# A change to a kernel

A Trainium2 kernel in raw Bass. Each change is traced through the code before it is run; then its result is given, and at the end why.

## The inputs

From the reference program:

~~~python
kernel_name = 'mk_early_fusion_d4_tok_img256_r4_555438'
~~~

The reference program's inputs, by name, type and shape:

~~~text
x: float32 [4, 1, 128, 512]
txt: float32 [4, 512, 64]
L0_tok_W: float32 [64, 64]
L0_tok_b: float32 [64]
L0_tok_pos_embed: float32 [1, 1024, 64]
L0_attn_Wq: float32 [64, 64]
L0_attn_bq: float32 [64]
L0_attn_Wk: float32 [64, 64]
L0_attn_bk: float32 [64]
L0_attn_Wv: float32 [64, 64]
L0_attn_bv: float32 [64]
L0_ffn_Wr: float32 [64, 8]
L0_ffn_br: float32 [8]
L0_ffn_W1: float32 [8, 64, 128]
L0_ffn_b1: float32 [8, 128]
L0_ffn_W2: float32 [8, 128, 64]
L0_ffn_b2: float32 [8, 64]
L0_ffn_gamma: float32 [64]
L0_ffn_beta: float32 [64]
L1_attn_w_qkv: float32 [192, 64]
L1_attn_b_qkv: float32 [192]
L1_attn_w_proj: float32 [64, 64]
L1_attn_b_proj: float32 [64]
L1_ffn_route_id: int32 [64]
L1_ffn_Wi: float32 [128, 64]
L1_ffn_bi: float32 [128]
L1_ffn_Wr: float32 [2, 16, 128, 128]
L1_ffn_br: float32 [2, 16, 128]
L1_ffn_Ws: float32 [2, 1, 128, 128]
L1_ffn_bs: float32 [2, 1, 128]
L1_ffn_Wo: float32 [64, 128]
L1_ffn_bo: float32 [64]
L2_attn_W: float32 [64, 64]
L2_attn_b: float32 [64]
L2_ffn_router_w: float32 [32, 64]
L2_ffn_router_b: float32 [32]
L2_ffn_W1: float32 [32, 64, 16]
L2_ffn_b1: float32 [32, 16]
L2_ffn_W2: float32 [32, 16, 64]
L2_ffn_b2: float32 [32, 64]
L3_attn_ln_gamma: float32 [64]
L3_attn_ln_beta: float32 [64]
L3_attn_Wq: float32 [64, 64]
L3_attn_bq: float32 [64]
L3_attn_Wk: float32 [64, 64]
L3_attn_bk: float32 [64]
L3_attn_Wv: float32 [64, 64]
L3_attn_bv: float32 [64]
L3_attn_Wpos: float32 [64, 64]
L3_attn_u_bias: float32 [4, 16]
L3_attn_v_bias: float32 [4, 16]
L3_attn_Wout: float32 [64, 64]
L3_attn_bout: float32 [64]
L3_ffn_ln1_w: float32 [64]
L3_ffn_ln2_w: float32 [64]
L3_ffn_wq: float32 [64, 64]
L3_ffn_wk: float32 [32, 64]
L3_ffn_wv: float32 [32, 64]
L3_ffn_wo: float32 [64, 64]
L3_ffn_router_w: float32 [8, 64]
L3_ffn_w1: float32 [8, 170, 64]
L3_ffn_w2: float32 [8, 64, 170]
L3_ffn_w3: float32 [8, 170, 64]
~~~

## The kernel

This version passes the check below. Parts that the changes do not touch are left out, as marked.

~~~python
import concourse.bass as bass
from concourse import mybir
from contextlib import ExitStack
import numpy as np
F32 = mybir.dt.float32
I32 = mybir.dt.int32
F32R = mybir.dt.float32r
BF16 = mybir.dt.bfloat16
ALU = mybir.AluOpType
ACT = mybir.ActivationFunctionType
AX = mybir.AxisListType
B, D, P = 4, 64, 128
NP_, NT = 1024, 512
S = NP_ + NT
T = S // P
TP = NP_ // P
NB = S // 512
E0, F0 = 8, 128
E1, HID1, GRP = 16, 128, 96
NG = S // GRP
GPB = 4
E2, H2 = 32, 16
C2 = E2 * H2 // P
HEADS, DH = 4, 16
E3, HC3 = 8, 85
TOPK = 64
CHUNKS, PER_CHUNK = 16, 16
CAND_OPS = 3 * CHUNKS
BIG = float(2.0 ** 100)
NEG = -4e30
LN_EPS, RMS_EPS = 1e-5, 1e-6
CAP0 = float(-(-(B * S * 5 // 4) // E0))
ENGINES = 4
SIGNALS = {
    "embed": {"pool_step": 1, "rstd_ready": 2, "xt_copied": 3, "emb_psum": 1, "xt_psum": 3, "q_psum": 3, "k_psum": 3,
        "v_psum": 2, "vec_step": 13, "var_ready": 2, "normed": 1},
    "attn0": {"probs_ready": 12, "pt_by_act": 24, "scores_ready": 12, "pt_psum": 36, "ctx_ready": 12,
        "max_ready": 12, "pt_by_vec": 12, "vec_step": 12, "ctx_copied": 12},
    "mean0": {"rstd_ready": 2, "mean_psum": 1, "logit_psum": 1, "vec_step": 12, "var_ready": 2, "normed": 1,
        "mean_ready": 1},
    "route0": {"exp_out": 3, "vec_step": 33, "exp_in": 3},
    "moe0": {"rstd_ready": 4, "xt_copied": 3, "hid_ready": 6, "xt_psum": 3, "hid_psum": 6, "out_psum": 2,
        "vec_step": 43, "var_ready": 4, "normed": 1, "weights_ready": 1},
    "qkv1": {"weights_spread": 4, "rstd_ready": 2, "xt_copied": 3, "high_ready": 12, "xt_psum": 3, "stack_psum": 12,
        "v_psum": 2, "vec_step": 12, "var_ready": 2, "normed": 1, "low_ready": 12},
    "attn1": {"probs_ready": 24, "pt_by_act": 48, "scores_ready": 24, "pt_psum": 72, "ctx_ready": 24,
        "max_ready": 24, "pt_by_vec": 24, "vec_step": 24, "ctx_copied": 24},
    "moe1": {"rstd_ready": 2, "xt_copied": 6, "hid_ready": 3, "expert_ready": 8, "xt_psum": 6, "proj_psum": 2,
        "hid_psum": 3, "expert_psum": 8, "out_psum": 2, "bias_ready": 1, "vec_step": 15, "var_ready": 2, "normed": 1},
    "sim2": {"pool_step": 1, "rstd_ready": 3, "xt_copied": 6, "xt_psum": 6, "v_psum": 2, "vec_step": 16,
        "var_ready": 3, "normed": 2},
    "attn2": {"row_copied": 12, "probs_ready": 12, "pt_by_act": 36, "scores_ready": 12, "unsure_summed": 12,
        "pt_psum": 36, "ctx_ready": 12, "cand_step": 576, "vec_step": 264, "unsure_ready": 12, "sparse_ready": 12,
        "ctx_copied": 12},
    "moe2": {"rstd_ready": 2, "xt_copied": 6, "hid_ready": 12, "xt_psum": 6, "logit_psum": 1, "hid_psum": 12,
        "out_psum": 2, "vec_step": 18, "var_ready": 2, "normed": 2},
    "rel3a": {"pool_step": 7, "upper_cleared": 1, "rstd_ready": 4, "rot_used": 6, "xt_copied": 3, "qv_ready": 6,
        "content_ready": 6, "xt_psum": 3, "v_psum": 2, "q_psum": 6, "k_psum": 6, "rot_psum": 6, "vec_step": 27,
        "bias_ready": 1, "var_ready": 4, "normed": 1, "v_copied": 1, "k_copied": 6, "rot_ready": 6},
    "attn3a": {"queries_alone": 24, "probs_ready": 24, "pt_by_act": 48, "scores_ready": 24, "side_ready": 24,
        "pt_psum": 72, "ctx_ready": 24, "vec_step": 48, "side_read": 24, "max_ready": 24, "pt_by_vec": 24,
        "ctx_copied": 24},
    "rel3b": {"pool_step": 6, "rot_used": 6, "qv_ready": 6, "content_ready": 6, "q_psum": 6, "k_psum": 6,
        "rot_psum": 6, "k_copied": 6, "rot_ready": 6},
    "attn3b": {"queries_alone": 24, "probs_ready": 24, "pt_by_act": 48, "scores_ready": 24, "side_ready": 24,
        "pt_psum": 72, "ctx_ready": 24, "vec_step": 48, "side_read": 24, "max_ready": 24, "pt_by_vec": 24,
        "ctx_copied": 24},
    "rope4": {"rstd_ready": 4, "xt_copied": 6, "xt_psum": 6, "proj_psum": 2, "qkv_psum": 3, "turned_ready": 3,
        "high_ready": 3, "low_ready": 3, "spread_ready": 3, "stack_psum": 18, "stack_by_act": 9, "stack_by_vec": 9, "rows_cleared": 4,
        "vec_step": 24, "var_ready": 4, "normed": 1},
    "attn4": {"part_ready": 64, "part_read": 64, "shift_ready": 3, "shift_psum": 3, "shift_by_act": 6, "shift_by_vec": 6,
# ... lines 72 to 77 left out
def const_layout():
    return [
        ("ident", P, P), ("mask_low", P, P), ("mask_line", P, P + 1),
        ("mean", P, P), ("half", P, 2 * T), ("iota8", P, 8), ("iota32", P, 32),
        ("tok_w", 65, D), ("pos", P, TP * D),
# ... lines 83 to 95 left out
CONST_AT = {}
# ... lines 97 to 100 left out
CONST_COLS = _at
EXPERT_AT = CONST_AT["w1_4"][1]
SETUP_AT = CONST_AT["rope_c"][1]
class Ledger:
    def __init__(self, nc, ctx):
        self.nc, self.seen = nc, {}
        names = ["phase_left", "res_free"] + sorted({n for p in SIGNALS.values() for n in p})
        self.sems = {n: ctx.enter_context(nc.semaphore(n)) for n in names}
        self.pass_ended, self.pass_opened, self.turn = (ctx.enter_context(nc.semaphore(n))
                                                        for n in ("pass_ended", "pass_opened", "turn"))
    def phases(self, phase):
        return [p for p in PLAN if phase in p][0]
    def before(self, phase, name):
        phases = self.phases(phase)
        return sum(SIGNALS[p].get(name, 0) for p in phases[:phases.index(phase)])
    def ended(self, phase):
        return (self.phases(phase).index(phase) + 1) * ENGINES
    def end_pass(self, eng, passes):
        eng.drain().then_inc(self.pass_ended, 1)
        if eng is self.nc.gpsimd:
            eng.wait_ge(self.pass_ended, passes * (ENGINES + 1))
            eng.sem_inc(self.turn, 1)
            nums = sorted(s.num for s in self.sems.values())
            assert nums == list(range(nums[0], nums[0] + len(nums)))
            eng.sem_clear(range(nums[0], nums[0] + len(nums)))
            eng.drain().then_inc(self.pass_opened, 1)
        else:
            eng.wait_ge(self.pass_opened, passes)
            eng.sem_inc(self.turn, 1)
class Phase:
    def __init__(self, ledger, name):
        self.led, self.name, self.mine = ledger, name, {}
    def mark(self, name):
        self.mine[name] = self.mine.get(name, 0) + 1
        seen = self.led.seen.setdefault(self.name, {})
        seen[name] = seen.get(name, 0) + 1
        return self.led.sems[name], 1
    def after(self, name, k):
        return self.led.sems[name], self.led.before(self.name, name) + k
    def own(self, name):
        return self.after(name, self.mine[name])
    def leave(self, eng):
        eng.drain().then_inc(self.led.sems["phase_left"], 1)
        eng.wait_ge(self.led.sems["phase_left"], self.led.ended(self.name))
PLAN = [
    ["embed", "attn0", "mean0"],
# ... lines 147 to 150 left out
def units_of(kind):
    heads = {"attn0": [0], "attn1": [0, 1], "attn2": [0], "attn3a": [0, 1], "attn3b": [2, 3]}[kind]
    return [(h, q) for h in heads for q in range(T)]
def build(nc, consts, patches, txt, route, w_route, pe_low, pe_up, out):
    with ExitStack() as ctx:
        def sb(name, shape, dt=F32):
            return ctx.enter_context(nc.sbuf_tensor(name, shape, dt))
        cst = sb("cst", [P, EXPERT_AT])
        with nc.sbuf_tensor("experts_in", [P, SETUP_AT - EXPERT_AT], F32) as experts_in:
# ... lines 160 to 170 left out
        with nc.sbuf_tensor("qlo", [P, 2, S], F32) as qlo, nc.sbuf_tensor("qup", [P, 2, S], F32) as qup:
# ... lines 172 to 187 left out
        negmax = sb("negmax", [P, 48])
        rowsum = sb("rowsum", [P, 48])
        qz = sb("qz", [P, HEADS, 2, P])
        rinv = sb("rinv", [P, 48])
        lg0 = sb("lg0", [P, B, E0])
        r0 = sb("r0", [P, 8, B, E0])
        r0s = sb("r0s", [P, 8, B])
        oh0 = sb("oh0", [P, B, 2 * E0])
        wt0 = sb("wt0", [P, B, 2 * E0])
        ohb = sb("ohb", [P, 2 * E0])
        wtb = sb("wtb", [P, 2 * E0])
        mean_t = sb("mean_t", [P, P])
        w1s = sb("w1s", [P, 2, F0])
        w2s = sb("w2s", [P, 2, D])
        b2s = sb("b2s", [P, 2, D])
        bias1 = sb("bias1", [P, 2, NG])
        bias3 = sb("bias3", [80, HEADS])
        lg = sb("lg", [P, 5, T * E3])
        wt4 = sb("wt4", [P, T, E3])
        route_sb = sb("route_sb", [1, B * NG], I32)
        ps = ctx.enter_context(nc.psum_tensor("ps", [P, 8, 512], F32))
        xp = qup[0:65, 0, 0:NP_]
        txt_in = qup[:, 1, 0:(T - TP) * D].rearrange("p (t d) -> p t d", d=D)
        prob = big[:, 0:2 * S].rearrange("p (s n) -> p s n", s=2)
        pt = big[:, 2 * S:4 * S].rearrange("p (s g n) -> p s g n", s=2, g=NB)
        hid = big[:, :].rearrange("p (c n) -> p c n", c=4)
        xt2 = qup[:, 0, :]
# ... lines 215 to 234 left out
        def K(name):
            rows, at, cols = CONST_AT[name]
            return cst[0:rows, at:at + cols]
        def W(name):
            _, at, cols = CONST_AT[name]
            return cst[:, at:at + cols]
        STACK_BANKS = (0, 1, 2, 3, 7)
        ident = K("ident")
# ... lines 243 to 253 left out
        def dsem(name):
            return ctx.enter_context(nc.semaphore(name))
# ... lines 256 to 262 left out
        CONST_DMAS = 16 * 8
        def chain(ph, eng):
            def link(ins):
                ins.then_inc(*ph.mark("vec_step"))
                eng.wait_ge(*ph.own("vec_step"))
            return link
        def pool_chain(ph, pool):
            def link(ins):
                ins.then_inc(*ph.mark("pool_step"))
                pool.wait_ge(*ph.own("pool_step"))
            return link
        def bc(ap, shape):
            return ap.unsqueeze(2).to_broadcast(shape)
        def per_token(ap):
            return ap.unsqueeze(1).to_broadcast([P, T, D])
        def norm_vec(ph, dve, src, dst, n, centre=True, eps=LN_EPS):
            done = [0, 0]
            tiles_of = [slice(0, T // 2), slice(T // 2, T)]
            def in_turn(step):
                for k, t in enumerate(tiles_of):
                    if done[k]:
                        dve.wait_ge(*ph.after("vec_step", done[k]))
                    step(t).then_inc(*ph.mark("vec_step"))
                    done[k] = ph.mine["vec_step"]
            def each(ap, t):
                return bc(ap[:, t], [P, T // 2, D])
# ... lines 289 to 305 left out
        def norm_pool(ph, pool, n):
            for k, t in enumerate((slice(0, T // 2), slice(T // 2, T))):
                pool.wait_ge(*ph.after("var_ready", 2 * n - 1 + k))
                nc.gpsimd.tensor_tensor(st[:, 4, t], st[:, 3, t], K("half")[:, t], ALU.pow).then_inc(*ph.mark("rstd_ready"))
                pool.wait_ge(*ph.own("rstd_ready"))
        def clear_upper(ph, pool):
            nc.gpsimd.memset(qlo[D:P, :, :], 0.0).then_inc(*ph.mark("pool_step"))
            pool.wait_ge(*ph.own("pool_step"))
        def ready_vec(ph, dve, name="normed"):
            nc.vector.tensor_copy(st[:, 15, 0:1], st[:, 4, 0:1]).then_inc(*ph.mark(name))
        def keep_clock(bank, n):
            for _ in range(n):
                nc.tensor.matmul(ps[:, bank, :], ident, K("pos"), start=True, stop=True)
        def transpose_pe(ph, src, banks, width=D):
            for t in range(T):
                ins = nc.tensor.transpose(ps[0:width, banks[t // 4], (t % 4) * P:(t % 4 + 1) * P], src[:, t, :], ident)
                if t % 4 == 3:
                    ins.then_inc(*ph.mark("xt_psum"))
        def transpose_act(ph, act, dst, banks, n0=0, width=D):
            for j in range(NB):
                act.wait_ge(*ph.after("xt_psum", n0 + j + 1))
                nc.scalar.copy(dst[0:width, 512 * j:512 * (j + 1)], ps[0:width, banks[j], :]).then_inc(*ph.mark("xt_copied"))
        def rows_pe(ph, w, src, banks, name, n=D):
            for t in range(T):
                ins = nc.tensor.matmul(ps[:, banks[t // 6], (t % 6) * n:(t % 6 + 1) * n], src[:, t * P:(t + 1) * P], w,
                                       start=True, stop=True)
                if t % 6 == 5:
                    ins.then_inc(*ph.mark(name))
        def rows_bank(banks, i, n=D):
            return ps[:, banks[i], 0:6 * n].rearrange("p (t d) -> p t d", d=n)
# ... lines 336 to 347 left out
        def qkv_act(ph, act):
            transpose_act(ph, act, xt, [0, 1, 2])
            for j in range(NB):
                act.wait_ge(*ph.after("k_psum", j + 1))
                nc.scalar.copy(kt[0:D, 512 * j:512 * (j + 1)], ps[0:D, (6 + j) % 8, :])
        def qkv_vec(ph, dve, scale):
            for j in range(NB):
                dve.wait_ge(*ph.after("q_psum", j + 1))
                nc.vector.tensor_scalar(qt[0:D, 512 * j:512 * (j + 1)], ps[0:D, 3 + j, :], scale, None, ALU.mult)
            for i in range(2):
                dve.wait_ge(*ph.after("v_psum", i + 1))
                nc.vector.tensor_copy(v[:, 6 * i:6 * i + 6, :], rows_bank([1, 2], i))
        def stack_blocks():
            return [(hd, j, w) for hd in range(2) for j in range(NB) for w in range(2)]
        def stack_pool(ph, pool):
            for w, name in enumerate(("q1", "k1")):
                for hd in range(2):
                    nc.gpsimd.tensor_copy(spread[:, w, hd, :, :],
                                          W(name)[:, 32 * hd:32 * hd + 32].unsqueeze(1).to_broadcast([P, 4, 32]))\
                        .then_inc(*ph.mark("weights_spread"))
                    pool.wait_ge(*ph.own("weights_spread"))
# ... lines 369 to 381 left out
        def stack_act(ph, act):
            transpose_act(ph, act, xt, [0, 1, 2])
            for i, (hd, j, w) in enumerate(stack_blocks()):
                act.wait_ge(*ph.after("stack_psum", i + 1))
                nc.scalar.activation((q_stack, k_stack)[w][:, hd, 512 * j:512 * (j + 1)].bitcast(F32R), ps[:, 3 + i % 5, :],
                                     ACT.Identity, scale=(float(32 ** -0.5), 1.0)[w]).then_inc(*ph.mark("high_ready"))
        def stack_vec(ph, dve):
            for i, (hd, j, w) in enumerate(stack_blocks()):
                dve.wait_ge(*ph.after("high_ready", i + 1))
                for a, b in (((64, 128),), ((32, 64), (96, 128)))[w]:
                    part = (q_stack, k_stack)[w][a:b, hd, 512 * j:512 * (j + 1)]
                    ins = nc.vector.scalar_tensor_tensor(part.bitcast(F32R), ps[a:b, 3 + i % 5, :],
                                                         (float(32 ** -0.5), 1.0)[w], part, ALU.mult, ALU.subtract)
                ins.then_inc(*ph.mark("low_ready"))
            for i in range(2):
                dve.wait_ge(*ph.after("v_psum", i + 1))
                nc.vector.tensor_copy(v[:, 6 * i:6 * i + 6, :], rows_bank([1, 2], i))
        def tiles(kind, q):
            return T
        def groups(kind, q):
            return -(-tiles(kind, q) // 4)
        def before_groups(kind, u):
            return sum(groups(kind, q) for _, q in units_of(kind)[:u])
        def slot_of(kind, u):
            return 0 if kind == "attn2" else u % 2
        def early(kind):
            return kind in ("attn0", "attn1")
        def copier(kind, g):
            return "pt_by_vec" if kind != "attn2" and g == 1 else "pt_by_act"
        def copied(kind, u, g):
            name = copier(kind, g)
            last = sum(copier(kind, i) == name for i in range(g + 1))
            return name, last + sum(copier(kind, i) == name for _, q in units_of(kind)[:u] for i in range(groups(kind, q)))
        def context_of(kind, hd):
            w, at = {"attn0": (D, 0), "attn1": (32, 32 * hd), "attn2": (D, 0)}.get(
                kind, (DH, DH * hd))
            return ps[:, 7, 448 + at:448 + at + w]
        def alone(kind):
            return kind.startswith("attn3")
        def head_rows(kind, hd):
            return (2, slice(64, 80)) if kind.startswith("attn3") else (hd, slice(32 * hd, 32 * hd + 32))
        def attn_pool(ph, pool, kind):
            link = pool_chain(ph, pool)
            for u, (hd, q) in enumerate(units_of(kind)):
                slot, rows = head_rows(kind, hd)
                if u >= 2:
                    pool.wait_ge(*ph.after("side_ready" if kind.startswith("attn3") else "scores_ready", u - 1))
                src = qlo[rows, hd % 2, :] if kind.startswith("attn3") else qt[rows, :]
                nc.gpsimd.tensor_copy(qz[rows, slot, u % 2, :], src[:, q * P:(q + 1) * P]).then_inc(*ph.mark("queries_alone"))
                pool.wait_ge(*ph.own("queries_alone"))
        def attn_pe(ph, pe, kind):
            units = units_of(kind)
            def scores(u, j):
                hd, q = units[u]
                if u >= len(units) or 4 * j >= tiles(kind, q):
                    return
                if j == 0 and u >= 2:
                    pe.wait_ge(*ph.after("row_copied" if kind == "attn2" else "probs_ready", u - 1))
                bank = ps[:, 3 * (u % 2) + j, :]
                lo, hi = 4 * j, min(4 * j + 4, tiles(kind, q))
                qs = slice(q * P, (q + 1) * P)
                if kind.startswith("attn3"):
                    s = hd % 2
                    cut = min(max(q, lo), hi)
                    parts = [(lo, cut, qlo, klo), (cut, hi, qup, kup)]
                    parts = [(a, b, qq, kk) for a, b, qq, kk in parts if a < b]
                    for a, b, qq, kk in parts:
                        ins = nc.tensor.matmul(bank[:, (a - lo) * P:(b - lo) * P], qq[:, s, qs], kk[:, s, a * P:b * P],
                                               start=True, stop=True)
                elif kind == "attn1":
                    ins = nc.tensor.matmul(bank, q_stack[:, hd, qs].bitcast(F32R), k_stack[:, hd, lo * P:hi * P].bitcast(F32R),
                                           start=True, stop=True)
                else:
                    qq = qt[:, qs]
                    if alone(kind):
                        pe.wait_ge(*ph.after("queries_alone", u + 1))
                        qq = qz[:, hd, u % 2, :]
                    ins = nc.tensor.matmul(bank[:, 0:(hi - lo) * P], qq, kt[:, lo * P:hi * P], start=True, stop=True)
                if hi == tiles(kind, q):
                    ins.then_inc(*ph.mark("scores_ready"))
            def side(u):
                hd, q = units[u]
                s = hd % 2
                if u >= 2:
                    pe.wait_ge(*ph.after("ctx_copied", u - 1))
                qs = slice(q * P, (q + 1) * P)
                n = min(P + 1, S - q * P)
                nc.tensor.matmul(ps[:, 7, 0:P], qlo[:, s, qs], klo[:, s, qs], start=True, stop=True)
                pe.wait_ge(*ph.after("queries_alone", u + 1))
                nc.tensor.matmul(ps[:, 7, P:P + n], qz[:, 2, u % 2, :], klo[:, s, q * P:q * P + n], start=True, stop=True)\
                    .then_inc(*ph.mark("side_ready"))
            def turn(u, g):
                if g == 0:
                    pe.wait_ge(*ph.after("probs_ready", u + 1))
                if g > 0:
                    pe.wait_ge(*ph.after(*copied(kind, u, g - 1)))
                elif u > 0:
                    pe.wait_ge(*ph.after(*copied(kind, u - 1, groups(kind, units[u - 1][1]) - 1)))
                n = min(4, tiles(kind, units[u][1]) - 4 * g)
                for i in range(n):
                    ins = nc.tensor.transpose(ps[:, 6, i * P:(i + 1) * P], prob[:, slot_of(kind, u), (4 * g + i) * P:(4 * g + i + 1) * P],
                                              ident)
                ins.then_inc(*ph.mark("pt_psum"))
            def context(u, g):
                hd, q = units[u]
                pe.wait_ge(*ph.after(*copied(kind, u, g)))
                if g == 0:
                    if u > 0:
                        pe.wait_ge(*ph.after("ctx_copied", u))
                    if kind.startswith("attn3") and u + 1 < len(units):
                        pe.wait_ge(*ph.after("side_read", u + 2))
                n = tiles(kind, q)
                for i in range(4 * g, min(4 * g + 4, n)):
                    ins = nc.tensor.matmul(ps[:, 7, 448:448 + D], pt[:, slot_of(kind, u), g, (i % 4) * P:(i % 4 + 1) * P],
                                           v[:, i, :], start=(i == 0), stop=(i == n - 1))
                if g == groups(kind, q) - 1:
                    ins.then_inc(*ph.mark("ctx_ready"))
            for u in (0, 1):
                for j in range(NB):
                    scores(u, j)
            if kind.startswith("attn3"):
                side(0)
            for u in range(len(units)):
                more = groups(kind, units[u][1])
                ahead = u + 2 < len(units)
                if kind == "attn2":
                    for j in range(NB if ahead else 0):
                        scores(u + 2, j)
                    ahead = False
                    pe.wait_ge(*ph.after("unsure_ready", u + 1))
                    nc.tensor.matmul(ps[:, 7, 0:1], K("mean"), unsure, start=True, stop=True).then_inc(*ph.mark("unsure_summed"))
                turn(u, 0)
                if ahead:
                    scores(u + 2, 0)
                if kind.startswith("attn3") and u + 1 < len(units):
                    if u == 0:
                        pe.wait_ge(*ph.after("side_read", 1))
                    else:
                        pe.wait_ge(*ph.after("ctx_copied", u))
                    side(u + 1)
                if more > 1:
                    turn(u, 1)
                context(u, 0)
                if ahead:
                    scores(u + 2, 1)
                if more > 2:
                    turn(u, 2)
                if more > 1:
                    context(u, 1)
                if ahead:
                    scores(u + 2, 2)
                if more > 2:
                    context(u, 2)
        def copy_group(ph, eng, kind, u, g, copy):
            q = units_of(kind)[u][1]
            n = min(4, tiles(kind, q) - 4 * g) * P
            eng.wait_ge(*ph.after("pt_psum", before_groups(kind, u) + g + 1))
            if u >= 2 or (u == 1 and kind == "attn2"):
                eng.wait_ge(*ph.after("ctx_ready", u if kind == "attn2" else u - 1))
            copy(pt[:, slot_of(kind, u), g, 0:n], ps[:, 6, 0:n]).then_inc(*ph.mark(copier(kind, g)))
        def attn_act(ph, act, kind):
            units = units_of(kind)
            def exps(u):
                q = units[u][1]
                n = tiles(kind, q) * P
                if kind == "attn2":
                    act.wait_ge(*ph.after("sparse_ready", u + 1))
                    src, bias = sparse, 0.0
                else:
                    act.wait_ge(*ph.after("max_ready", u + 1))
                    src = ps[:, 3 * (u % 2):3 * (u % 2) + NB, :].rearrange("p b n -> p (b n)")[:, 0:n]
                    bias = negmax[:, u:u + 1]
                if kind == "attn2" and u >= 1:
                    act.wait_ge(*ph.after("pt_psum", before_groups(kind, u)))
                elif u >= 2:
                    act.wait_ge(*ph.after("pt_psum", before_groups(kind, u - 1)))
                nc.scalar.activation(prob[:, slot_of(kind, u), 0:n], src, ACT.Exp, bias=bias,
                                     accum_out=rowsum[:, u:u + 1]).then_inc(*ph.mark("probs_ready"))
            def copy_row(u):
                act.wait_ge(*ph.after("scores_ready", u + 1))
                if u >= 2:
                    act.wait_ge(*ph.after("sparse_ready", u - 1))
                nc.scalar.copy(row_copy[u % 2], ps[:, 3 * (u % 2):3 * (u % 2) + NB, :].rearrange("p b n -> p (b n)"))\
                    .then_inc(*ph.mark("row_copied"))
            if kind == "attn2":
                copy_row(0)
                copy_row(1)
            else:
                exps(0)
            for u in range(len(units)):
                if kind == "attn2":
                    if u + 2 < len(units):
                        copy_row(u + 2)
                    exps(u)
                for g in range(groups(kind, units[u][1])):
                    if copier(kind, g) == "pt_by_act":
                        copy_group(ph, act, kind, u, g, nc.scalar.copy)
                    if g == 0 and u + 1 < len(units) and kind != "attn2" and not kind.startswith("attn3"):
                        exps(u + 1)
                if u + 1 < len(units) and kind.startswith("attn3"):
                    exps(u + 1)
        def attn_vec(ph, dve, kind, dest):
# ... lines 584 to 599 left out
            def place_side(u):
                hd, q = units[u]
                flat = ps[:, 3 * (u % 2):3 * (u % 2) + NB, :].rearrange("p b n -> p (b n)")
                dve.wait_ge(*ph.after("scores_ready", u + 1))
                dve.wait_ge(*ph.after("side_ready", u + 1))
                m = min(P + 1, S - q * P)
                link(nc.vector.copy_predicated(flat[:, q * P:(q + 1) * P], K("mask_low").bitcast(I32), ps[:, 7, 0:P]))
                ins = nc.vector.copy_predicated(flat[:, q * P:q * P + m], K("mask_line")[:, 0:m].bitcast(I32),
                                                ps[:, 7, P:P + m])
                ins.then_inc(*ph.mark("side_read"))
                dve.wait_ge(*ph.own("side_read"))
            def maxima(u):
                hd, q = units[u]
                n = tiles(kind, q) * P
                flat = ps[:, 3 * (u % 2):3 * (u % 2) + NB, :].rearrange("p b n -> p (b n)")
                if kind != "attn2":
                    dve.wait_ge(*ph.after("scores_ready", u + 1))
                if kind == "attn2":
                    row, cand_c = row_copy[u % 2], cand[u % 2].rearrange("p (c k) -> p c k", c=CHUNKS)
                    ahead = u + 1 < len(units)
                    def beside(step):
                        if ahead and step == 4:
                            dve.wait_ge(*ph.after("row_copied", u + 2))
                        if ahead and step >= 4:
                            for i in range(4 * (step - 4), 4 * (step - 3)):
                                candidates(u + 1, i)
                    src = cand[u % 2]
                    for r in range(TOPK // 8):
                        nc.vector.max(top8[:, r, :], src).then_inc(*ph.mark("vec_step"))
                        k = ph.mine["vec_step"]
                        beside(2 * r)
                        dve.wait_ge(*ph.after("vec_step", k))
                        nc.vector.match_replace(cand_left, top8[:, r, :], src, -4.0).then_inc(*ph.mark("vec_step"))
                        k = ph.mine["vec_step"]
                        beside(2 * r + 1)
                        dve.wait_ge(*ph.after("vec_step", k))
                        src = cand_left
                    link(nc.vector.max(top8[:, TOPK // 8, :], src))
                    last = top8[:, TOPK // 8 - 1, 7:8]
                    if u >= 1:
                        dve.wait_ge(*ph.after("probs_ready", u))
                    link(nc.vector.tensor_reduce(limit, cand_c[:, :, PER_CHUNK - 1], AX.X, ALU.max))
                    link(nc.vector.tensor_tensor(limit, limit, top8[:, TOPK // 8, 0:1], ALU.max))
                    nc.vector.tensor_tensor(unsure, limit, last, ALU.is_ge).then_inc(*ph.mark("unsure_ready"))
                    link(nc.vector.scalar_tensor_tensor(sparse, row, last, row, ALU.is_ge, ALU.mult))
                    dve.wait_ge(*ph.after("unsure_summed", u + 1))
                    link(nc.vector.tensor_scalar(unsure_any, ps[0:1, 7, 0:1], 0.0, None, ALU.is_gt))
                    any_row = dve.value_load(unsure_any, min_val=0, max_val=1)
                    with dve.If(any_row > 0):
                        src = row
                        for r in range(TOPK // 8):
                            nc.vector.max(top8[:, r, :], src)
                            dve.drain()
                            nc.vector.match_replace(sparse, top8[:, r, :], src, -4.0)
                            dve.drain()
                            src = sparse
                        nc.vector.scalar_tensor_tensor(sparse, sparse, -3.0, row, ALU.is_lt, ALU.mult)
                        dve.drain()
                    nc.vector.tensor_copy(limit, last).then_inc(*ph.mark("sparse_ready"))
                    return
                nc.vector.tensor_reduce(negmax[:, u:u + 1], flat[:, 0:n], AX.X, ALU.max, negate=True)\
                    .then_inc(*ph.mark("max_ready"))
            if kind == "attn2":
                dve.wait_ge(*ph.after("row_copied", 1))
                for i in range(CAND_OPS):
                    candidates(0, i)
                dve.wait_ge(*ph.own("cand_step"))
            if kind.startswith("attn3"):
                place_side(0)
            maxima(0)
            if early(kind):
                maxima(1)
            for u in range(len(units)):
                hd, q = units[u]
                if u + 1 < len(units):
                    if kind.startswith("attn3"):
                        place_side(u + 1)
                    elif not early(kind):
                        maxima(u + 1)
                for g in range(groups(kind, q)):
                    if copier(kind, g) == "pt_by_vec":
                        copy_group(ph, dve, kind, u, g, nc.vector.tensor_copy)
                if u + 1 < len(units) and kind.startswith("attn3"):
                    maxima(u + 1)
                if u + 2 < len(units) and early(kind):
                    maxima(u + 2)
                dve.wait_ge(*ph.after("probs_ready", u + 1))
                link(nc.vector.reciprocal(rinv[:, u:u + 1], rowsum[:, u:u + 1]))
                dve.wait_ge(*ph.after("ctx_ready", u + 1))
                dest(u, hd, q, context_of(kind, hd), rinv[:, u:u + 1]).then_inc(*ph.mark("ctx_copied"))
        def q4(e):
            return (q_stack, q_more)[e // 2][:, e % 2, :]
        def k4(g):
            return k_stack[:, g, :]
        def parts4(jb):
            return [(hd, 4 * jb + i, lo, min(lo + 8, 4 * jb + i + 1))
                    for i in range(4) for hd in range(HEADS) for lo in range(0, 4 * jb + i + 1, 8)]
        def parts_before(jb):
            return sum(len(parts4(i)) for i in range(jb))
        def steps4(jb):
            return 4 * (jb + 1)
        def cross_before(jb):
            return sum(HEADS * steps4(i) for i in range(jb))
        def reach(jb, kt):
            return max(0, kt - 4 * jb) * P
# ... lines 705 to 721 left out
            def shifts(jb):
                pe.wait_ge(*ph.after("shift_ready", jb + 1))
                if jb >= 2:
                    pe.wait_ge(*ph.after("ctx_written", jb - 1))
                for i in range(4):
                    ins = nc.tensor.matmul(ps[:, 4, i * P:(i + 1) * P], shift[:, i, :], ident, start=True, stop=True)
                ins.then_inc(*ph.mark("shift_psum"))
# ... lines 729 to 745 left out
            def weigh(jb, kt):
                n = cross_before(jb) + HEADS * kt
                off = reach(jb, kt)
                if kt == 0 and jb >= 1:
                    pe.wait_ge(*ph.after("sums_copied", jb))
                pe.wait_ge(*ph.after("cross_done", n + HEADS))
                for hd in range(HEADS):
                    ins = nc.tensor.matmul(ps[32 * hd:32 * hd + 32, 7, off:512], v4[:, kt, hd // 2, :],
                                           weight[:, (n + hd) % 8, off:512], start=(kt == 0), stop=(kt == steps4(jb) - 1))
                if kt == steps4(jb) - 1:
                    ins.then_inc(*ph.mark("sums_ready"))
            def turn_back(jb):
                pe.wait_ge(*ph.after("sums_copied", jb + 1))
                if jb >= 1:
                    pe.wait_ge(*ph.after("ctx_written", jb))
                if jb + 1 < NB:
                    pe.wait_ge(*ph.after("shift_by_act", 2 * (jb + 2)))
                    pe.wait_ge(*ph.after("shift_by_vec", 2 * (jb + 2)))
                for i in range(4):
                    ins = nc.tensor.transpose(ps[:, 4, i * P:(i + 1) * P], sums[:, i * P:(i + 1) * P], ident)
                ins.then_inc(*ph.mark("turn_psum"))
# ... lines 767 to 786 left out
            def shift_rows(jb):
                act.wait_ge(*ph.after("shift_psum", jb + 1))
                for hd in (0, 1):
                    nc.scalar.copy(q4(hd)[64:66, 512 * jb:512 * (jb + 1)].bitcast(F32R), ps[32 * hd:32 * hd + 2, 4, :])\
                        .then_inc(*ph.mark("shift_by_act"))
# ... lines 792 to 806 left out
        def causal_vec(ph, dve):
            link = chain(ph, dve)
            def give(jb):
                dve.wait_ge(*ph.after("turn_psum", jb + 1))
                out4 = ps[:, 4, :].rearrange("p (t e d) -> p t e d", t=4, e=HEADS)
                scale = rinv[:, 0:16].rearrange("p (t e) -> p t e", e=HEADS)
                link(nc.vector.reciprocal(scale, out4[:, :, :, DH]))
                nc.vector.tensor_tensor(ctxt[:, 4 * jb:4 * jb + 4, :].rearrange("p t (e d) -> p t e d", e=HEADS),
                                        out4[:, :, :, 0:DH], scale.unsqueeze(3).to_broadcast([P, 4, HEADS, DH]), ALU.mult)\
                    .then_inc(*ph.mark("ctx_written"))
# ... lines 817 to 840 left out
        def add_to_h(u, hd, q, o, r):
            return nc.vector.scalar_tensor_tensor(h[:, q, :], o, r, h[:, q, :], ALU.mult, ALU.add)
        def to_ctxt(w):
            def put(u, hd, q, o, r):
                return nc.vector.tensor_scalar(ctxt[:, q, w * hd:w * hd + w], o, r, None, ALU.mult)
            return put
        def top2_onehots(link, src, oh1, oh2, tmp, m, iota, shape):
            for oh, s in ((oh1, src), (oh2, tmp)):
                link(nc.vector.tensor_reduce(m, s, AX.X, ALU.max))
                link(nc.vector.tensor_tensor(oh, s, bc(m, shape), ALU.is_equal))
                link(nc.vector.tensor_tensor(oh, oh, iota, ALU.mult))
                link(nc.vector.tensor_reduce(m, oh, AX.X, ALU.max))
                link(nc.vector.tensor_tensor(oh, oh, bc(m, shape), ALU.is_equal))
                if oh is oh1 and oh2 is not None:
                    link(nc.vector.scalar_tensor_tensor(tmp, oh, -BIG, src, ALU.mult, ALU.add))
                if oh2 is None:
                    return
# ... lines 858 to 870 left out
            def load_tokens(b):
                sp.dma_start(xp, patches[bass.ds(b, 1), :, :].rearrange("a p n -> (a p) n")).then_inc(patches_in, 16)
                sp.dma_start(txt_in, txt[bass.ds(b, 1), :, :].rearrange("a (t p) d -> (a p) t d", p=P)).then_inc(patches_in, 16)
            def load_experts(b):
                for g in range(NG):
                    e = sp.value_load(route_sb[0:1, bass.ds(b * NG + g, 1)], min_val=0, max_val=E1 - 1)
                    for layer in range(2):
                        sp.dma_start(rw[:, layer, g, :], w_route[layer, bass.ds(e, 1), :, :].rearrange("a p n -> (a p) n"))\
                            .then_inc(weights_in, 16)
# ... lines 880 to 892 left out
            def store_row(b):
                sp.wait_ge(led.sems["phase_left"], led.ended("moe4"))
                sp.dma_start(out[bass.ds(b, 1), :, :].rearrange("a (t p) d -> (a p) t d", p=P), res[:, :, :])\
                    .then_inc(stored, 16)
# ... lines 897 to 988 left out
        def _(act):
# ... lines 990 to 1006 left out
            with act.Fori(0, B) as b:
# ... lines 1008 to 1086 left out
                for i in range(0, 6 * NB, 2):
# ... lines 1088 to 1090 left out
                    nc.scalar.activation(dst[0:64, 512 * j:512 * (j + 1)].bitcast(F32R), ps[0:64, STACK_BANKS[i % 5], :],
                                         ACT.Identity, scale=0.25 if e < HEADS else 1.0).then_inc(*ph.mark("stack_by_act"))
                ph.leave(act)
                ph = Phase(led, "attn4")
# ... lines 1095 to 1350 left out
        @block.vector
        def _(dve):
            dve.wait_ge(consts_in, CONST_DMAS)
            for layer in range(2):
                nc.vector.tensor_tensor(wsi[:, layer, :], wsi[:, layer, :], ident, ALU.add)
            nc.vector.memset(w_qkv4[:, :], 0.0)
            nc.vector.tensor_copy(ident_b[:, :], ident)
            nc.vector.tensor_scalar(future_b[:, :], setup_in[:, 2 * S + 544:2 * S + 544 + P].bitcast(I32), NEG, None, ALU.mult)
            nc.vector.drain()
            at = 2 * S
            for n, (heads, step, to) in enumerate(((HEADS, 1, 0), (2, 2, 64))):
                w = setup_in[0:64, at + 256 * n:at + 256 * n + P].rearrange("p (e z) -> p e z", z=32 * step)
                nc.vector.tensor_copy(w_qkv4[0:64, to:to + DH * heads].rearrange("p (e d) -> p e d", d=DH), w[:, :, 0:DH])
            nc.vector.tensor_copy(w_qkv4[0:64, 96:P], setup_in[0:64, at + 512:at + 544])
            dve.wait_ge(tables_psum, 1)
            for k in range(2):
                nc.vector.tensor_copy(rope_t[:, k, :, :], ps[:, 1 + k, 0:T * DH].rearrange("p (t d) -> p t d", d=DH))
            dve.drain().then_inc(tables_copied, 1)
            rough = big[:, 0:SETUP_AT - EXPERT_AT]
            nc.vector.tensor_copy(rough.bitcast(F32R), experts_in[:, :])
            nc.vector.drain()
            nc.vector.tensor_tensor(experts[D:P, :].bitcast(F32R), experts_in[D:P, :], rough[D:P, :], ALU.subtract)
            nc.vector.tensor_copy(experts[0:D, :].bitcast(F32R), experts_in[0:D, :])
# ... lines 1374 to 1438 left out
            with dve.Fori(0, B) as b:
# ... lines 1440 to 1592 left out
                for i in range(1, 6 * NB, 2):
# ... lines 1594 to 1596 left out
                    nc.vector.tensor_scalar(dst[0:64, 512 * j:512 * (j + 1)].bitcast(F32R), ps[0:64, STACK_BANKS[i % 5], :],
                                            0.25 if e < HEADS else 1.0, None, ALU.mult).then_inc(*ph.mark("stack_by_vec"))
                ph.leave(dve)
                ph = Phase(led, "attn4")
# ... lines 1601 to 1621 left out
                L = [lg[:, i, :].rearrange("p (t e) -> p t e", e=E3) for i in range(5)]
# ... lines 1623 to 1644 left out
                def mix(j):
                    dve.wait_ge(*ph.after("down_psum", E3 * (j + 1)))
                    if j == 0:
                        dve.wait_ge(led.sems["res_free"], 1)
                    for t in range(4):
                        tt = 4 * j + t
                        link(nc.vector.tensor_tensor(moe_w.rearrange("p (e d) -> p e d", e=E3),
                                                     ps[:, 4 + t, :].rearrange("p (e d) -> p e d", e=E3),
                                                     bc(wt4[:, tt, :], [P, E3, D]), ALU.mult))
                        link(nc.vector.tensor_reduce(sq[:, tt, :], moe_w.rearrange("p (e d) -> p d e", e=E3), AX.X, ALU.add))
                        nc.vector.tensor_tensor(res[:, tt, :], sq[:, tt, :], y[:, tt, :], ALU.add).then_inc(*ph.mark("mixed"))
# ... lines 1656 to 1689 left out
    def pe(pos):
        t = np.zeros((D, len(pos)))
        t[0::2], t[1::2] = np.sin(w[:, None] * pos), np.cos(w[:, None] * pos)
        return t
# ... lines 1694 to 1700 left out
    for hd in range(HEADS):
# ... lines 1702 to 1706 left out
    def aug(w, bias):
        return np.concatenate([w.T, bias[None, :]], 0)
    def rep(vec):
        return np.repeat(vec.reshape(1, -1), P, 0)
# ... lines 1711 to 1739 left out
    for hd in range(HEADS):
# ... lines 1741 to 1767 left out
    for name, (rows, at, cols) in CONST_AT.items():
# ... lines 1769 to 1776 left out
def kernel(**inputs):
# ... lines 1778 to 1784 left out
    args = {k[3:]: nc.dram_tensor(k, a.shape, _mybir.dt.from_np(a.dtype), kind="ExternalInput").ap() for k, a in arrays.items()}
    out = nc.dram_tensor("out_dram", (B, S, D), F32, kind="ExternalOutput").ap()
# ... lines 1787 to 1790 left out
~~~

## The check

Each version is built for the chip and then run in the instruction-level simulator with its race detector on. The run must end, and the outputs must be finite and agree with the reference within bounds. A version can fail by a data race, a semaphore race, a deadlock, NaN or inf, wrong values, a read of memory that it has not written, or a refusal by the build. The simulator fills memory that was never written with NaN and refuses most reads of bytes that still belong to an earlier tile. The race detector takes semaphore waits and drains, with what follows from them, as order. Queue order serves between TensorE's matmuls and transposes, except in the row-tile case below; on another engine it does not order a compute instruction's write after an earlier compute instruction's read, whatever the distance. It also counts as data races, when nothing orders them, two engines on one PSUM bank and 32-partition quadrant, reads included; two matmuls from different row tiles of one tiling mode into one bank and quadrant; and two Pool instructions in which different Q7 cores both read or both write the same 16 partitions, the cores being counted from each operand's start partition. A wait on an engine's compute instruction covers its earlier compute instructions. Most reads of SBUF or PSUM bytes last written under another tensor's name are refused, padding included.

## Change 1, to the kernel above

~~~diff
--- before.py
+++ after.py
@@ -34,7 +34,7 @@
 SIGNALS = {
     "embed": {"pool_step": 1, "rstd_ready": 2, "xt_copied": 3, "emb_psum": 1, "xt_psum": 3, "q_psum": 3, "k_psum": 3,
         "v_psum": 2, "vec_step": 13, "var_ready": 2, "normed": 1},
-    "attn0": {"probs_ready": 12, "pt_by_act": 24, "scores_ready": 12, "pt_psum": 36, "ctx_ready": 12,
+    "attn0": {"strips_ready": 12, "strips_copied": 12, "probs_ready": 12, "pt_by_act": 24, "scores_ready": 12, "pt_psum": 36, "ctx_ready": 12,
         "max_ready": 12, "pt_by_vec": 12, "vec_step": 12, "ctx_copied": 12},
     "mean0": {"rstd_ready": 2, "mean_psum": 1, "logit_psum": 1, "vec_step": 12, "var_ready": 2, "normed": 1,
         "mean_ready": 1},
@@ -43,7 +43,7 @@
         "vec_step": 43, "var_ready": 4, "normed": 1, "weights_ready": 1},
     "qkv1": {"weights_spread": 4, "rstd_ready": 2, "xt_copied": 3, "high_ready": 12, "xt_psum": 3, "stack_psum": 12,
         "v_psum": 2, "vec_step": 12, "var_ready": 2, "normed": 1, "low_ready": 12},
-    "attn1": {"probs_ready": 24, "pt_by_act": 48, "scores_ready": 24, "pt_psum": 72, "ctx_ready": 24,
+    "attn1": {"strips_ready": 24, "strips_copied": 24, "probs_ready": 24, "pt_by_act": 48, "scores_ready": 24, "pt_psum": 72, "ctx_ready": 24,
         "max_ready": 24, "pt_by_vec": 24, "vec_step": 24, "ctx_copied": 24},
     "moe1": {"rstd_ready": 2, "xt_copied": 6, "hid_ready": 3, "expert_ready": 8, "xt_psum": 6, "proj_psum": 2,
         "hid_psum": 3, "expert_psum": 8, "out_psum": 2, "bias_ready": 1, "vec_step": 15, "var_ready": 2, "normed": 1},
@@ -57,12 +57,12 @@
     "rel3a": {"pool_step": 7, "upper_cleared": 1, "rstd_ready": 4, "rot_used": 6, "xt_copied": 3, "qv_ready": 6,
         "content_ready": 6, "xt_psum": 3, "v_psum": 2, "q_psum": 6, "k_psum": 6, "rot_psum": 6, "vec_step": 27,
         "bias_ready": 1, "var_ready": 4, "normed": 1, "v_copied": 1, "k_copied": 6, "rot_ready": 6},
-    "attn3a": {"queries_alone": 24, "probs_ready": 24, "pt_by_act": 48, "scores_ready": 24, "side_ready": 24,
+    "attn3a": {"strips_ready": 24, "strips_copied": 24, "queries_alone": 24, "probs_ready": 24, "pt_by_act": 48, "scores_ready": 24, "side_ready": 24,
         "pt_psum": 72, "ctx_ready": 24, "vec_step": 48, "side_read": 24, "max_ready": 24, "pt_by_vec": 24,
         "ctx_copied": 24},
     "rel3b": {"pool_step": 6, "rot_used": 6, "qv_ready": 6, "content_ready": 6, "q_psum": 6, "k_psum": 6,
         "rot_psum": 6, "k_copied": 6, "rot_ready": 6},
-    "attn3b": {"queries_alone": 24, "probs_ready": 24, "pt_by_act": 48, "scores_ready": 24, "side_ready": 24,
+    "attn3b": {"strips_ready": 24, "strips_copied": 24, "queries_alone": 24, "probs_ready": 24, "pt_by_act": 48, "scores_ready": 24, "side_ready": 24,
         "pt_psum": 72, "ctx_ready": 24, "vec_step": 48, "side_read": 24, "max_ready": 24, "pt_by_vec": 24,
         "ctx_copied": 24},
     "rope4": {"rstd_ready": 4, "xt_copied": 6, "xt_psum": 6, "proj_psum": 2, "qkv_psum": 3, "turned_ready": 3,
@@ -197,6 +197,8 @@
         ohb = sb("ohb", [P, 2 * E0])
         wtb = sb("wtb", [P, 2 * E0])
         mean_t = sb("mean_t", [P, P])
+        strips = sb("strips", [P, 2, P])
+        fold = {32: sb("fold32", [P, 32]), 64: sb("fold64", [P, 64])}
         w1s = sb("w1s", [P, 2, F0])
         w2s = sb("w2s", [P, 2, D])
         b2s = sb("b2s", [P, 2, D])
@@ -415,7 +417,9 @@
         def context_of(kind, hd):
             w, at = {"attn0": (D, 0), "attn1": (32, 32 * hd), "attn2": (D, 0)}.get(
                 kind, (DH, DH * hd))
-            return ps[:, 7, 448 + at:448 + at + w]
+            return ps[:, 7, 448 + (at if kind == "attn2" else 0):448 + (at if kind == "attn2" else 0) + w]
+        def strip_width(kind):
+            return D if kind == "attn0" else 32
         def alone(kind):
             return kind.startswith("attn3")
         def head_rows(kind, hd):
@@ -462,8 +466,6 @@
             def side(u):
                 hd, q = units[u]
                 s = hd % 2
-                if u >= 2:
-                    pe.wait_ge(*ph.after("ctx_copied", u - 1))
                 qs = slice(q * P, (q + 1) * P)
                 n = min(P + 1, S - q * P)
                 nc.tensor.matmul(ps[:, 7, 0:P], qlo[:, s, qs], klo[:, s, qs], start=True, stop=True)
@@ -482,27 +484,45 @@
                     ins = nc.tensor.transpose(ps[:, 6, i * P:(i + 1) * P], prob[:, slot_of(kind, u), (4 * g + i) * P:(4 * g + i + 1) * P],
                                               ident)
                 ins.then_inc(*ph.mark("pt_psum"))
-            def context(u, g):
+            def context_2(u, g):
+                pe.wait_ge(*ph.after(*copied(kind, u, g)))
+                if g == 0 and u > 0:
+                    pe.wait_ge(*ph.after("ctx_copied", u))
+                for i in range(4 * g, 4 * g + 4):
+                    ins = nc.tensor.matmul(ps[:, 7, 448:448 + D], pt[:, slot_of(kind, u), g, (i % 4) * P:(i % 4 + 1) * P],
+                                           v[:, i, :], start=(i == 0), stop=(i == T - 1))
+                if g == NB - 1:
+                    ins.then_inc(*ph.mark("ctx_ready"))
+            def context(u):
                 hd, q = units[u]
-                pe.wait_ge(*ph.after(*copied(kind, u, g)))
-                if g == 0:
-                    if u > 0:
-                        pe.wait_ge(*ph.after("ctx_copied", u))
-                    if kind.startswith("attn3") and u + 1 < len(units):
-                        pe.wait_ge(*ph.after("side_read", u + 2))
-                n = tiles(kind, q)
-                for i in range(4 * g, min(4 * g + 4, n)):
-                    ins = nc.tensor.matmul(ps[:, 7, 448:448 + D], pt[:, slot_of(kind, u), g, (i % 4) * P:(i % 4 + 1) * P],
-                                           v[:, i, :], start=(i == 0), stop=(i == n - 1))
-                if g == groups(kind, q) - 1:
-                    ins.then_inc(*ph.mark("ctx_ready"))
+                w = strip_width(kind)
+                n = P // w
+                for g in range(NB):
+                    pe.wait_ge(*ph.after(*copied(kind, u, g)))
+                if u > 0:
+                    pe.wait_ge(*ph.after("strips_copied", u))
+                at = {"attn0": 0, "attn1": 32 * hd}.get(kind, 32 * (hd // 2))
+                for i in range(T):
+                    s = i % n
+                    ins = nc.tensor.matmul(ps[w * s:w * s + w, 7, 264:264 + P], v[:, i, at:at + w],
+                                           pt[:, u % 2, i // 4, (i % 4) * P:(i % 4 + 1) * P],
+                                           start=(i < n), stop=(i >= T - n), skip_group_check=True)
+                ins.then_inc(*ph.mark("strips_ready"))
+            def join(u):
+                hd, q = units[u]
+                w = strip_width(kind)
+                pe.wait_ge(*ph.after("strips_copied", u + 1))
+                if u > 0:
+                    pe.wait_ge(*ph.after("ctx_copied", u))
+                side = fold[w][:, DH * (hd % 2):DH * (hd % 2) + DH] if kind.startswith("attn3") else fold[w][:, :]
+                nc.tensor.matmul(context_of(kind, hd), strips[:, u % 2, :], side, start=True, stop=True)\
+                    .then_inc(*ph.mark("ctx_ready"))
             for u in (0, 1):
                 for j in range(NB):
                     scores(u, j)
             if kind.startswith("attn3"):
                 side(0)
             for u in range(len(units)):
-                more = groups(kind, units[u][1])
                 ahead = u + 2 < len(units)
                 if kind == "attn2":
                     for j in range(NB if ahead else 0):
@@ -514,30 +534,33 @@
                 if ahead:
                     scores(u + 2, 0)
                 if kind.startswith("attn3") and u + 1 < len(units):
-                    if u == 0:
-                        pe.wait_ge(*ph.after("side_read", 1))
-                    else:
-                        pe.wait_ge(*ph.after("ctx_copied", u))
+                    pe.wait_ge(*ph.after("side_read", u + 1))
                     side(u + 1)
-                if more > 1:
-                    turn(u, 1)
-                context(u, 0)
+                turn(u, 1)
+                if kind == "attn2":
+                    context_2(u, 0)
+                elif u > 0:
+                    context(u - 1)
                 if ahead:
                     scores(u + 2, 1)
-                if more > 2:
-                    turn(u, 2)
-                if more > 1:
-                    context(u, 1)
+                turn(u, 2)
+                if kind == "attn2":
+                    context_2(u, 1)
+                elif u > 0:
+                    join(u - 1)
                 if ahead:
                     scores(u + 2, 2)
-                if more > 2:
-                    context(u, 2)
+                if kind == "attn2":
+                    context_2(u, 2)
+            if kind != "attn2":
+                context(len(units) - 1)
+                join(len(units) - 1)
         def copy_group(ph, eng, kind, u, g, copy):
             q = units_of(kind)[u][1]
             n = min(4, tiles(kind, q) - 4 * g) * P
             eng.wait_ge(*ph.after("pt_psum", before_groups(kind, u) + g + 1))
             if u >= 2 or (u == 1 and kind == "attn2"):
-                eng.wait_ge(*ph.after("ctx_ready", u if kind == "attn2" else u - 1))
+                eng.wait_ge(*(ph.after("ctx_ready", u) if kind == "attn2" else ph.after("strips_ready", u - 1)))
             copy(pt[:, slot_of(kind, u), g, 0:n], ps[:, 6, 0:n]).then_inc(*ph.mark(copier(kind, g)))
         def attn_act(ph, act, kind):
             units = units_of(kind)
@@ -669,6 +692,17 @@
             maxima(0)
             if early(kind):
                 maxima(1)
+            def take(u):
+                dve.wait_ge(*ph.after("strips_ready", u + 1))
+                if u >= 2:
+                    dve.wait_ge(*ph.after("ctx_ready", u - 1))
+                nc.vector.tensor_copy(strips[:, u % 2, :], ps[:, 7, 264:264 + P]).then_inc(*ph.mark("strips_copied"))
+            def give(u):
+                hd, q = units[u]
+                dve.wait_ge(*ph.after("probs_ready", u + 1))
+                link(nc.vector.reciprocal(rinv[:, u:u + 1], rowsum[:, u:u + 1]))
+                dve.wait_ge(*ph.after("ctx_ready", u + 1))
+                dest(u, hd, q, context_of(kind, hd), rinv[:, u:u + 1]).then_inc(*ph.mark("ctx_copied"))
             for u in range(len(units)):
                 hd, q = units[u]
                 if u + 1 < len(units):
@@ -679,14 +713,19 @@
                 for g in range(groups(kind, q)):
                     if copier(kind, g) == "pt_by_vec":
                         copy_group(ph, dve, kind, u, g, nc.vector.tensor_copy)
+                if kind != "attn2" and u > 0:
+                    take(u - 1)
                 if u + 1 < len(units) and kind.startswith("attn3"):
                     maxima(u + 1)
                 if u + 2 < len(units) and early(kind):
                     maxima(u + 2)
-                dve.wait_ge(*ph.after("probs_ready", u + 1))
-                link(nc.vector.reciprocal(rinv[:, u:u + 1], rowsum[:, u:u + 1]))
-                dve.wait_ge(*ph.after("ctx_ready", u + 1))
-                dest(u, hd, q, context_of(kind, hd), rinv[:, u:u + 1]).then_inc(*ph.mark("ctx_copied"))
+                if kind == "attn2":
+                    give(u)
+                elif u > 0:
+                    give(u - 1)
+            if kind != "attn2":
+                take(len(units) - 1)
+                give(len(units) - 1)
         def q4(e):
             return (q_stack, q_more)[e // 2][:, e % 2, :]
         def k4(g):
@@ -1354,6 +1393,9 @@
             for layer in range(2):
                 nc.vector.tensor_tensor(wsi[:, layer, :], wsi[:, layer, :], ident, ALU.add)
             nc.vector.memset(w_qkv4[:, :], 0.0)
+            nc.vector.tensor_tensor(fold[64][:, :], ident[:, 0:D], ident[:, D:P], ALU.add)
+            nc.vector.drain()
+            nc.vector.tensor_tensor(fold[32][:, :], fold[64][:, 0:32], fold[64][:, 32:64], ALU.add)
             nc.vector.tensor_copy(ident_b[:, :], ident)
             nc.vector.tensor_scalar(future_b[:, :], setup_in[:, 2 * S + 544:2 * S + 544 + P].bitcast(I32), NEG, None, ALU.mult)
             nc.vector.drain()
~~~

### Trace

1. The diff, in order.
- `SIGNALS`: `strips_ready` and `strips_copied` are added to attn0 (12 each) and to attn1, attn3a and attn3b (24 each).
- New SBUF: `strips` [128, 2, 128] and `fold32`, `fold64`, all F32.
- `context_of`: column 448 of bank 7 for every kind but attn2. `strip_width` is 64 for attn0, else 32.
- `side`: the `ctx_copied` wait goes.
- PE: `context_2` keeps the old form for attn2. `context(u)` writes `ps[.., 7, 264:392]`. `join(u)` writes bank 7 at 448.
- PE loop: the wait before `side(u + 1)` is now `side_read` u+1. `context(u - 1)` follows `turn(u, 1)`, and `join(u - 1)` follows `turn(u, 2)`.
- `copy_group`: the slot reuse wait is now `strips_ready` u-1.
- DVE: `take(u - 1)` and `give(u - 1)` run in trip u, with a tail after the loop.
- Setup: three instructions build the folds.

2. Are the folds built and legal? `fold[64]` is `ident[:, 0:D] + ident[:, D:P]`, so row p has a 1 at column p mod 64. A drain follows, then `fold[32]` adds its halves, giving a 1 at p mod 32. `ident` is loaded by then, since `dve.wait_ge(consts_in, CONST_DMAS)` stands first. All operands start at partition 0. Other DVE work with drains follows before the loop. Growth is 1024 + 128 + 256 = 1408 bytes per partition; the total cannot be formed from the printed lines.

3. Are the new matmuls correct in value? For attn0, w = 64 and n = 2: even tiles go to partitions 0-63 and odd tiles to 64-127, six matmuls each. For w = 32, n = 4 and each strip gets three. `start=(i < n)` opens each strip once. The Trainium skill's PSUM page says that `first_mm` clears the bank only on the quadrants it writes, so the strips do not clear each other. No other bank 7 matmul is issued between i = 0 and i = 11, so no clear falls inside a group. Output starts 0, 32, 64 and 96 are column tiles with full K = 128, so there are no different row tiles. The output is the context transposed, [w, 128]; `strips` as lhsT with the fold gives [128, w], the sum of the strips. For attn3, hd = 1 takes fold columns 16:32 of v columns 0:32, which is head 1. The values hold.

4. Do counts match? attn0 has 12 units: `context` marks `strips_ready` in trips 1 to 11 and once in the tail, 12. `take` gives 12, `join` gives `ctx_ready` 12, and `give` gives `ctx_copied` 12 and `vec_step` 12. The 24-unit kinds scale the same. attn2 keeps `ctx_ready` through `context_2`. The totals agree with the table.

5. Can it deadlock in attn0? DVE trip 0: `copy_group(0, 1)` needs `turn(0, 1)`, and `maxima(2)` needs `scores(2, 2)`, which PE reaches after `turn(0, 2)`. DVE trip 1: `copy_group(1, 1)` needs `turn(1, 1)`; `take(0)` needs `context(0)`, issued right after it; `maxima(3)` needs `scores(3, 2)`, issued after `join(0)`, which needs only `strips_copied` 1 from `take(0)`; `give(0)` needs `join(0)`. At u = 2, `copy_group` waits for `strips_ready` 1, marked in PE trip 1. In the tail, `context(11)`, `take(11)`, `join(11)` and `give(11)` follow each other, with `join(11)` waiting for `ctx_copied` 11 from `give(10)` in DVE trip 11. No cycle appears.

6. Which waits went with the old `context`? It had `ctx_copied` u before the first matmul into bank 7, and for attn3 `side_read` u+2. The new one has `copied` for the three groups and `strips_copied` u. Does anything keep `context(1)` behind `give(0)`, whose `dest` reads `ps[:, 7, 448:512]`?
- DVE trip 1 runs `copy_group(1, 1)`, `take(0)` (`strips_copied` = 1), `maxima(3)`, then `give(0)`.
- PE after `join(0)`: `scores(3, 2)`, then trip 2: `turn(2, 0)`, `scores(4, 0)`, `turn(2, 1)`, `context(1)`.
- `turn(2, 0)` needs `probs_ready` 3 and `copied(1, 2)`. The former is `exps(2)`, which needs `max_ready` 3 from `maxima(2)` in DVE trip 0. The latter is an ACT copy that needs `pt_psum` 6.
- `scores(4, 0)` needs `probs_ready` 3 again.
- `turn(2, 1)` needs `copied(2, 0)`, an ACT copy that needs `pt_psum` 7 and `strips_ready` 1.
- `context(1)` needs `copied(1, 0..2)`; group 1 is the DVE copy in trip 1, before `take(0)`. It also needs `strips_copied` 1, which is `take(0)` itself.

None of these reaches `give(0)` or anything later on DVE. The latest DVE instruction covered is `take(0)`. `join(1)` does wait for `ctx_copied` 1, but it is issued after `context(1)`.

7. Do the two accesses meet in one bank and quadrant? `context(1)` writes bank 7, columns 264:392, partitions 0-63 and 64-127. `give(0)` reads bank 7, columns 448:512, on all 128 partitions. The columns are disjoint, but the PSUM page states that two engines on one bank and quadrant collide whichever bytes they touch. In a middle trip the pair is `context(u - 1)` against `give(u - 2)`, the same. In the other direction, `give(0)` waits only for `ctx_ready` 1, which is `join(0)`, earlier than `context(1)`. The pair is unordered both ways.

8. What of attn3? In trip 1 PE issues `side(2)`, `turn(1, 1)`, `context(0)`. DVE's `place_side(2)` reads `ps[:, 7, 0:P]` after `side_ready` 3. `context(0)` waits for no `side_read` 3, and `turn(1, 1)` needs only the ACT copy of unit 1 group 0. That is a second unordered pair on bank 7. `side(u + 1)` can likewise meet `give(u - 2)`, since its `ctx_copied` wait went.

9. Are the `strips` slots safe? `take(2)` overwrites slot 0 after `ctx_ready` 1, that is after `join(0)` has read it. `pt` slot reuse is covered by `strips_ready`, after the matmuls that read it. Those close.

10. Weighing: values, counts, fold set-up and progress hold on the printed lines. The conflict of step 6 exists by the order of waits on every schedule, is first met in attn0 at unit 2, and comes before the attn3 ones. The forecast is a PSUM bank race between TensorE's strip matmuls and VectorE's context read. Part of `attn_vec` is left out, but the lines that order `take` and `give` are printed.

Verdict before the run: it fails with a data race (chance of passing: 4 in 100).

### Result

The version failed with a data race.

~~~text
PsumBankConflict: PSUM bank conflict (core 0): DVE READ(ps) and the earlier PE WRITE(ps) both use PSUM bank 7, partitions 0-31, and nothing orders them: the earlier instruction is PE instruction #140 and engine DVE is only synchronized with PE instructions through #120.
Prior Instruction I-3014 :  PE Matmult out=[dt.float32@ps_set+3848:[[4096, 64], [1, 128]]] in=[dt.float32@big_set+5888:[[6144, 128], [1, 128]], dt.float32@v_set+640:[[768, 128], [1, 64]]] start_tensor_calc=False stop_tensor_calc=True tile_size=(128, 64) tile_position=(0, 0) 
Current Instruction I-8856 : DVE TensorScalarPtr wait:S[ctx_ready]>=1 out=[dt.float32@h_set:[[768, 128], [1, 64]]] in=[dt.float32@ps_set+4032:[[4096, 128], [1, 64]], dt.float32@rinv_set:[[48, 128], [1, 1]], dt.float32@h_set:[[768, 128], [1, 64]]] op0=AluOpType.mult reverse0=False op1=AluOpType.add reverse1=False apply_transpose=False is_tensor_scalar_addr=False is_scalar_tensor_tensor=True is_tensor_tensor_scan=False negate_second_output=False  update:S[ctx_copied]++1
~~~

## Trying a fix

Steps 6 and 7 found it: the PE write at `ps_set+3848` (3584 + 264), `v_set+640`, is tile 10 of `context(1)`; the DVE read at `ps_set+4032`, waiting for `ctx_ready` 1, is `give(0)`. Step 8's two attn3 pairs need waits as well.

~~~diff
--- before.py
+++ after.py
@@ -501,5 +501,7 @@
                     pe.wait_ge(*ph.after(*copied(kind, u, g)))
                 if u > 0:
-                    pe.wait_ge(*ph.after("strips_copied", u))
+                    pe.wait_ge(*ph.after("ctx_copied", u))
+                if kind.startswith("attn3") and u + 2 < len(units):
+                    pe.wait_ge(*ph.after("side_read", u + 3))
                 at = {"attn0": 0, "attn1": 32 * hd}.get(kind, 32 * (hd // 2))
                 for i in range(T):
@@ -536,4 +538,6 @@
                 if kind.startswith("attn3") and u + 1 < len(units):
                     pe.wait_ge(*ph.after("side_read", u + 1))
+                    if u >= 2:
+                        pe.wait_ge(*ph.after("ctx_copied", u - 1))
                     side(u + 1)
                 turn(u, 1)
~~~

Each bank 7 write now waits for the last VectorE read: `context(u - 1)` for `give(u - 2)` and, in attn3, `place_side(u + 1)`; `side(u + 1)` for `give(u - 2)`; `join` already waits for `take`. The reads wait for the newest write. Every awaited read depends only on PE work issued earlier, so no cycle appears, and no count changes. The remaining risk is a fault in later phases that the first stop hid, or in left-out lines; it looks small. Chance of passing: 88 in 100.

The patched version passed the check.

The run confirms that the added waits remove the reported conflict and that no second fault shows in the simulator; the patched version was not run on a chip. It cures the fault and keeps the strips and the delayed `join`. It gives up the overlap of `context(u)` with `give(u - 1)`. The attn3 waits had no run of their own and are not proven separately.

## Why change 1 failed

The rule comes from the check and the Trainium skill's PSUM page: two engines on one bank and 32-partition quadrant collide even at disjoint columns. That page measures an error status and mostly wrong reads when the two accesses overlap in time, so a chip could be harmed. Before the change, the old `context` waited for `ctx_copied` u, and `side` for `ctx_copied` u-1.

The trace in hindsight. The forecast was right, and by the right cause: step 6 decided it, and the message names the same pair. One statement of the argument is false. Step 7 says "`give(0)` waits only for `ctx_ready` 1"; `give(0)` also waits for `probs_ready` 1, and DVE has by then waited for `scores_ready` 4 in `maxima(3)`. The PE instruction behind that signal is in `scores(3, 2)`, after `join(0)` but still before `context(1)`, so the finding stands. Step 1 also excepts attn2 from column 448, but attn2 has `at` 0 and starts there too; nothing turns on this. The attn3 pairs of step 8 were not reached, since the failure came first; the patched version orders both. Its pass also supports steps 2 to 5 and 9 on values, counts, progress and slots under the simulator.

To carry over. When a matmul moves ahead of a reader in a software pipeline, list the waits of the removed block and check every other engine's access to that PSUM bank and quadrant, even at disjoint columns.
